# A change to a kernel

A Trainium2 kernel in raw Bass. Each change is traced through the code before it is run; then its result is given, and at the end why.

## The inputs

From the reference program:

~~~python
kernel_name = 'mk_adaln_ffn_d2_seqx_r4_22bd80'
~~~

The reference program's inputs, by name, type and shape:

~~~text
x: float32 [32, 64, 1024]
itok_B_0_15: int32 [32]
itok_B_3_7: int32 [32]
L0_cond_weights: float32 [16, 64, 64]
L0_ffn_lora_A: float32 [8, 16, 1024]
L0_ffn_lora_B: float32 [8, 1024, 16]
L0_ffn_W: float32 [1024, 1024]
L0_ffn_bias: float32 [1024]
L0_ffn_lora_weights: float32 [8]
L1_cond_A: float32 [8, 1024, 16]
L1_cond_B: float32 [8, 16, 1024]
L1_ffn_gate_codes: int32 [2752, 1024]
L1_ffn_gate_scales: float32 [2752, 16]
L1_ffn_up_codes: int32 [2752, 1024]
L1_ffn_up_scales: float32 [2752, 16]
L1_ffn_down_codes: int32 [1024, 2752]
L1_ffn_down_scales: float32 [1024, 43]
~~~

## The kernel

This version passes the check below. Parts that the changes do not touch are left out, as marked.

~~~python
from contextlib import ExitStack
import numpy as np
import concourse.bass as bass
from concourse import mybir
F32 = mybir.dt.float32
F32R = mybir.dt.float32r
I32 = mybir.dt.int32
ALU = mybir.AluOpType
ACT = mybir.ActivationFunctionType
ds = bass.ds
NF4 = [-1.0, -0.6961928009986877, -0.5250730514526367, -0.39491748809814453, -0.28444138169288635,
       -0.18477343022833234, -0.09105003625154495, 0.0, 0.07958029955625534, 0.16093020141124725,
       0.24611230194568634, 0.33791524171829224, 0.44070982933044434, 0.5626170039176941,
       0.7229568362236023, 1.0]
MID = 8
UPPER = [(0.08134990185499191, 0.07958029955625534), (0.0918029248714447, 0.06250645220279694),
         (0.12190713733434677, -0.046918708831071854), (0.2770431339740753, -0.9393019676208496)]
LOWER = [(0.09105003625154495, 0.09105003625154495), (0.09966794401407242, 0.11423040181398392),
         (0.1301555186510086, 0.2558600902557373), (0.30380719900131226, 1.430457592010498)]
LINES = [UPPER[1], LOWER[0], LOWER[1], UPPER[2], LOWER[2], UPPER[3], LOWER[3]]
NLINES = len(LINES)
TAKEN_BY = [1, 2, 2, 3, 4, 5, 6]
COMBOS = 7
def check_lines():
    for code, level in enumerate(NF4):
        at = [np.float32(np.float64(code - MID) * m + c) for m, c in UPPER + LOWER]
        at[0] = np.float32(np.float32(code - MID) * np.float32(UPPER[0][0])) + np.float32(UPPER[0][1])
        up, low = max(0.0, *at[:4]), min(0.0, *at[4:])
        assert np.float32(up + low) == np.float32(level)
def adaln_ffn(nc, x, cond_id, adapter_id, cond_w, lora_a, lora_b, w0, bias0, lora_w, ad_a, ad_b,
              gate_codes, gate_scales, up_codes, up_scales, down_codes, down_scales, out):
    check_lines()
    SAMPLES, CH, D = x.shape
    P = 128
    ROWS = SAMPLES * CH
    NT = ROWS // P
    PER = P // CH
    DC = D // P
    HALF = 512
    NCOND = cond_w.shape[0]
    NAD, RANK, _ = ad_b.shape
    NR = NAD * RANK
    LORA_SCALE = 32 / lora_a.shape[1]
    HID = gate_codes.shape[0]
    BLK = D // gate_scales.shape[1]
    SB = gate_scales.shape[1]
    DSB = down_scales.shape[1]
    CHUNKS = HID // P
    REM = HID - CHUNKS * P
    G = 3
    GROUPS = CHUNKS // G
    NB = ROWS // HALF
    TPB = HALF // P
    ITER_A = 7
    UPI = 2 * CHUNKS // ITER_A
    TAIL_U = 2 * CHUNKS
    DOWN_U = TAIL_U + 1
    assert NR == P and 2 * REM == P and GROUPS * G == CHUNKS and ITER_A * UPI == TAIL_U
    assert UPI == 6 and NT == 2 * ITER_A + 2 and GROUPS % 2 == 1 and BLK == 64 and RANK == 16
    RING = 4
    x_rows = x.rearrange("s c d -> (s c) d")
    out_rows = out.rearrange("s c d -> (s c) d")
    x1_dram = nc.dram_tensor("x1_scratch", [ROWS, D], F32, kind="Internal").ap()
    ga_hi_dram = nc.dram_tensor("ga_hi_scratch", [CHUNKS + 1, P, 2 * P], F32, kind="Internal").ap()
    ga_lo_dram = nc.dram_tensor("ga_lo_scratch", [CHUNKS + 1, P, 2 * P], F32, kind="Internal").ap()
    with ExitStack() as ctx:
        def sb(name, shape, dt, where=ctx):
            return where.enter_context(nc.sbuf_tensor(name, shape, dt))
        def sem(name):
            return ctx.enter_context(nc.semaphore(name))
        ident = sb("ident", [P, P], F32)
        mid = sb("mid", [P, 1], I32)
        one = sb("one", [P, 1], F32)
# ... lines 74 to 84 left out
        cond_bd = sb("cond_bd", [P, NT, P], F32, phase_a)
        ring_more = sb("ring_more", [P, NLINES - RING, D], F32, phase_a)
        val_more = sb("val_more", [P, D], F32, phase_a)
        codes_more = sb("codes_more", [P, D], I32, phase_a)
        ad_at = sb("ad_at", [P, DC, NAD, RANK], F32, phase_a)
        wt = sb("wt", [P, 2, DC, P], F32, phase_a)
        xs = sb("xs", [P, 2, D], F32, phase_a)
        y_hi = sb("y_hi", [P, DC, P], F32R, phase_a)
        y_lo = sb("y_lo", [P, DC, P], F32R, phase_a)
        x1s = sb("x1s", [P, D], F32, phase_a)
        x1t = sb("x1t", [P, DC, P], F32, phase_a)
        ad_bt = sb("ad_bt", [P, DC, P], F32, phase_a)
        bias_b = sb("bias_b", [P, D], F32, phase_a)
        ga_hi = sb("ga_hi", [P, 2 * P], F32R, phase_a)
        ga_lo = sb("ga_lo", [P, 2 * P], F32R, phase_a)
        la = sb("la", [P, D], F32, phase_a)
        lb = sb("lb", [P, NAD, DC, RANK], F32, phase_a)
        gu_scales = sb("gu_scales", [P, CHUNKS + 1, 2, SB], F32, phase_a)
        lw = sb("lw", [P, NAD], F32, phase_a)
        cond_ids = sb("cond_ids", [1, SAMPLES], I32, phase_a)
        ad_ids = sb("ad_ids", [P, SAMPLES], I32, phase_a)
        part_i = sb("part_i", [P, 1], I32, phase_a)
        part_ad = sb("part_ad", [P, 1], I32, phase_a)
        part_f = sb("part_f", [P, 1], F32, phase_a)
        lbt = val_more[:, :]
        ad_braw = val[:, 1, :]
        ad_araw = ring[:, 1, :].rearrange("p (n q r) -> p n q r", n=NAD, q=DC)
        lbq = ring[:, 0, :].rearrange("p (q n r) -> p q n r", n=NAD, q=DC)
        ga_f = la[:, 0:2 * P]
        bx_f = la[:, 2 * P:3 * P]
        w_chunk = [x1s[:, :].rearrange("p (q j) -> p q j", q=DC), x1t[:, :, :]]
        phase_a.close()
        acc = sb("acc", [P, NT, D], F32)
        st_hi = sb("st_hi", [P, G + 1, 2, P], F32R)
        st_lo = sb("st_lo", [P, G + 1, 2, P], F32R)
        wd_hi = sb("wd_hi", [P, 2, G, D], F32R)
        wd_lo = sb("wd_lo", [P, 2, G, D], F32R)
        in_hi = sb("in_hi", [P, 2, G, HALF], F32R)
        in_lo = sb("in_lo", [P, 2, G, HALF], F32R)
        inter = sb("inter", [P, 2, HALF], F32)
        ps_y = ctx.enter_context(nc.psum_tensor("ps_y", [P, D], F32))
        ps_z = ctx.enter_context(nc.psum_tensor("ps_z", [P, D], F32))
        ps_t = ctx.enter_context(nc.psum_tensor("ps_t", [P, D], F32))
        ps_g = ctx.enter_context(nc.psum_tensor("ps_g", [P, HALF], F32))
        ps_u = ctx.enter_context(nc.psum_tensor("ps_u", [P, HALF], F32))
        ps_o = [ps_y, ps_z]
        ids_in = sem("ids_in")
        ad_ids_in = sem("ad_ids_in")
# ... lines 133 to 138 left out
        bd_in = [sem(f"bd_in{k}") for k in range(PER)]
        w_in = [sem(f"w_in{k}") for k in range(2)]
        x_in = [sem(f"x_in{k}") for k in range(2)]
        codes_in = [sem(f"codes_in{k}") for k in range(3)]
        down_codes_in = [sem(f"down_codes_in{k}") for k in range(2)]
        stage_in = [sem(f"stage_in{k}") for k in range(G + 1)]
        acc_in = [sem(f"acc_in{k}") for k in range(NB)]
        x1_out = sem("x1_out")
        ga_out = sem("ga_out")
        out_done = sem("out_done")
        consts_ready = sem("consts_ready")
        ident_ready = sem("ident_ready")
        bd_zeroed = sem("bd_zeroed")
        part_ready = sem("part_ready")
        mask_step = sem("mask_step")
        lw_ready = sem("lw_ready")
        ad_at_ready = sem("ad_at_ready")
        lb_scaled = sem("lb_scaled")
        setup_t = sem("setup_t")
        setup_evac = sem("setup_evac")
        we_mm = sem("we_mm")
        we_hi_ready = sem("we_hi_ready")
        we_lo_ready = sem("we_lo_ready")
        shifted = sem("shifted")
        lines = sem("lines")
        combo = sem("combo")
        summed = sem("summed")
        scaled = sem("scaled")
        t_done = sem("t_done")
        wt_ready = sem("wt_ready")
        ga_mm = sem("ga_mm")
        ga_evac = sem("ga_evac")
        ga_step = sem("ga_step")
        ga_split = sem("ga_split")
        y_mm = sem("y_mm")
        y_hi_ready = sem("y_hi_ready")
# ... lines 175 to 193 left out
        LAST = GROUPS - 1
        def is_last(g):
            return isinstance(g, int) and g == LAST
        def chunks_of(g):
            return G + 1 if is_last(g) else G
        def rows_of(k):
            return REM if k == G else P
        def chunk_no(g, b, k):
            return NB * G * g + chunks_of(g) * b + k
        def chunk_slot(g, b, k):
            return (chunks_of(g) * b + k) % 2
        def next_chunk(g, b, k):
            if k < 0 or (b == NB - 1 and is_last(g)):
                return None
            then = (g, b + 1, k) if b < NB - 1 else (g + 1, 0, k)
            return then if k < chunks_of(then[0]) else None
        def next_unit(g, b):
            if is_last(g) or b < 0:
                return None
            return b if b < G or is_last(g + 1) else None
        def par_of(g, k):
            return (g + k) % 2
        def gate_up_banks(g, b, k):
            if b > 0 or not isinstance(g, int) or g > 0 or k == 0:
                return ps_g[:, :], ps_u[:, :]
            return ps_o[k % 2][:, 0:HALF], ps_o[k % 2][:, HALF:D]
        def half_slot(parts, more, b, k, rows):
            if k == G:
                return more[0:rows, 1, 1, (b % 2) * HALF:(b % 2 + 1) * HALF]
            return parts[0:rows, b % 2, k, :]
        def load_conds(eng, m, halves, signals):
            for half in halves:
                cid = eng.value_load(cond_ids[0:1, ds(PER * m + half, 1)], min_val=0, max_val=NCOND - 1)
                eng.dma_start(cond_bd[half * CH:(half + 1) * CH, ds(m, 1), half * CH:(half + 1) * CH],
                              cond_w[ds(cid, 1), :, :].rearrange("a c e -> c a e")).then_inc(signals[half], 16)
        def val_slot(n3):
            return val_more[:, :] if n3 == 2 else val[:, n3, :]
        def codes_slot(n3):
            return codes_more[:, :] if n3 == 2 else codes[:, n3, :]
        def line_slot(k, own):
            return ring_more[:, k - RING, :] if own and k >= RING else ring[:, k % RING, :]
        def wait(eng, semaphore, count):
            if not isinstance(count, int) or count > 0:
                eng.wait_ge(semaphore, count)
        block = ctx.enter_context(nc.Block())
        @block.sync
        def _(sp):
            def load_x(tile, slot):
                if not isinstance(tile, int) or tile > 1:
                    sp.wait_ge(y_mm, tile - 1)
                    sp.wait_ge(xb_ready, tile - 1)
                sp.dma_start(xs[:, slot, :], x_rows[ds(tile * P, P), :]).then_inc(x_in[slot], 16)
            def load_gu(n, slot, up, chunk):
                if not isinstance(n, int) or n > 2:
                    sp.wait_ge(lines, NLINES * (n - 2) + 1)
                sp.dma_start(codes_slot(slot), (up_codes if up else gate_codes)[ds(chunk * P, P), :]
                             ).then_inc(codes_in[slot], 16)
            def load_down(n, slot, col, width, count, signal):
                sp.wait_ge(lines, count)
                sp.dma_start(codes[:, slot, :].rearrange("p (t i) -> p t i", t=DC)[:, :, 0:width],
                             down_codes.rearrange("(t p) i -> p t i", p=P)[:, :, ds(col, width)]
                             ).then_inc(signal, 16)
            def load_down_chunk(c, behind_a=0, width=P):
                n, par = DOWN_U + c, 1 - c % 2 if isinstance(c, int) else None
                load_down(n, par, c * P, width, NLINES * (n - 1) + behind_a, down_codes_in[par])
            def store_x1(tile):
                sp.wait_ge(x1_ready, tile + 1)
                sp.dma_start(x1_dram[ds(tile * P, P), :], x1s[:, :]).then_inc(x1_out, 16)
            def store_ga(chunk):
                sp.wait_ge(ga_split, chunk + 1)
                for src, dst in ((ga_hi, ga_hi_dram), (ga_lo, ga_lo_dram)):
                    sp.dma_start(dst[ds(chunk, 1), :, :].rearrange("a p n -> p a n"),
                                 src[:, :].bitcast(F32).rearrange("p (a n) -> p a n", a=1)
                                 ).then_inc(ga_out, 16)
# ... lines 268 to 277 left out
            load_x(1, 1)
            def iteration(i, first=False, last=False):
                for s in range(UPI):
                    n = UPI * i + s + 3
                    if not last or s < UPI // 2:
                        load_gu(n, s % 3, (s + 1) % 2, G * i + (s + 3) // 2)
                    elif s == UPI // 2:
                        sp.wait_ge(lines, NLINES * (n - 2) + 1)
                        for half, src in enumerate((gate_codes, up_codes)):
                            sp.dma_start(codes[half * REM:(half + 1) * REM, 0, :], src[CHUNKS * P:HID, :]
                                         ).then_inc(codes_in[0], 16)
                    elif s == UPI // 2 + 1:
                        load_down(n, 1, 0, P, NLINES * (n - 2) + 1, codes_in[1])
                    if s == 1 and not first:
                        store_ga(G * i - 1)
                    if s % 3 == 2:
                        load_x(2 * i + 2 + s // 3, s // 3)
                        store_x1(2 * i + s // 3)
                    if s == 3:
                        store_ga(G * i)
                    if s == 5:
                        store_ga(G * i + 1)
# ... lines 300 to 327 left out
        def _(pool):
            pool.memset(ident[:, :], 0.0).then_inc(ident_ready, 1)
            pool.wait_ge(ident_ready, 1)
            pool.affine_select(out=ident[:, :], in_=ident[:, :], compare_op=ALU.not_equal, fill=1.0, base=0,
                               pattern=[[-1, P]], channel_multiplier=1).then_inc(ident_ready, 1)
            pool.iota(part_i[:, :], pattern=[[0, 1]], base=0, channel_multiplier=1).then_inc(part_ready, 1)
            def shift(slot, signal, loads):
                pool.wait_ge(signal, 16 * loads)
                pool.tensor_tensor(codes_slot(slot), codes_slot(slot), mid[:, :].to_broadcast([P, D]), ALU.subtract
                                   ).then_inc(shifted, 1)
            def shift_down(par, loads):
                shift(par, down_codes_in[par], loads)
            def scale(n, par, slot, scales, blocks=None):
                v = val_slot(slot)
                pool.wait_ge(combo, COMBOS * (n + 1))
                pool.tensor_tensor(v, v, lower[:, par, :], ALU.add).then_inc(summed, 1)
                pool.wait_ge(summed, n + 1)
                b = v.rearrange("p (b j) -> p b j", j=BLK) if blocks is None else blocks(v)
                pool.tensor_tensor(b, b, scales, ALU.mult).then_inc(scaled, 1)
            def gu_scale(chunk, kind):
                return gu_scales[:, ds(chunk, 1), kind, :].rearrange("p a b -> p (a b)").unsqueeze(2
                                 ).to_broadcast([P, SB, BLK])
            def add_bias(tile, slot, i):
                pool.wait_ge(x_in[slot], 16 * (i + 1))
                wait(pool, x1_out, 16 * tile)
                wait(pool, x1t_mm, tile)
                pool.tensor_tensor(x1s[:, :], xs[:, slot, :], bias_b[:, :], ALU.add).then_inc(xb_ready, 1)
            def split_ga(chunk):
                pool.wait_ge(ga_evac, chunk + 1)
                wait(pool, ga_out, 32 * chunk)
                pool.tensor_tensor(ga_hi[:, :], ga_f, one[:, :].to_broadcast([P, 2 * P]), ALU.mult
                                   ).then_inc(ga_step, 1)
                pool.wait_ge(ga_step, chunk + 1)
                pool.tensor_tensor(ga_lo[:, :], ga_f, ga_hi[:, :].bitcast(F32), ALU.subtract
                                   ).then_inc(ga_split, 1)
            def split_bx(tile):
                hi, lo = bx_hi[:, ds(tile * P, P)], bx_lo[:, ds(tile * P, P)]
                pool.wait_ge(bx_masked, tile + 1)
                pool.tensor_tensor(hi, bx_f, one[:, :].to_broadcast([P, P]), ALU.mult
                                   ).then_inc(bx_step, 1)
                pool.wait_ge(bx_step, tile + 1)
                pool.tensor_tensor(lo, bx_f, hi.bitcast(F32), ALU.subtract).then_inc(bx_split, 1)
            def iteration(i, first=False, last=False):
                for s in range(UPI):
                    n, par = UPI * i + s, s % 2
                    if s % 3 == 1 and (s > 1 or not first):
                        add_bias(2 * i + s // 3, s // 3, i)
                    slot = (s + 2) % 3
                    shift(slot, codes_in[slot], 2 * i + (s + 2) // 3 + 1 + (last and s == UPI - 2))
                    if s == 5 or (s == 2 and not first):
                        split_bx(2 * i + s // 3 - 1)
                    if s % 2 == 1 and (s > 1 or not first):
                        split_ga(G * i + s // 2 - 1)
                    scale(n, par, s % 3, gu_scale(G * i + s // 2, par))
                    if first and s == 1:
                        pool.wait_ge(bias_in, 16)
                        pool.wait_ge(we_mm, DC)
                        add_bias(0, 0, 0)
            pool.memset(mid[:, :], MID).then_inc(consts_ready, 1)
# ... lines 387 to 394 left out
            pool.wait_ge(scales_in, 16 * 5)
            iteration(0, first=True)
            with pool.Fori(1, ITER_A - 1) as i:
                iteration(i)
            iteration(ITER_A - 1, last=True)
            def scale_down(c, par):
                scale(DOWN_U + c, par, par, d_scales[:, :, ds(2 * c, 2)].unsqueeze(3).to_broadcast([P, DC, 2, BLK]),
                      lambda v: v.rearrange("p (t b j) -> p t b j", t=DC, j=BLK))
# ... lines 403 to 420 left out
                    scale_down(2 * j + 1 + par, par)
            shift_down(0, (CHUNKS + 1) // 2)
            scale_down(CHUNKS - 2, 0)
            scale_down(CHUNKS - 1, 1)
            scale(DOWN_U + CHUNKS, 0, 0, d_scales[:, :, DSB - 1:DSB].to_broadcast([P, DC, BLK]),
                  lambda v: v.rearrange("p (t j) -> p t j", t=DC)[:, :, 0:REM])
        @block.scalar
        def _(act):
            act.dma_start(lb[:, :, :, :].rearrange("p n q r -> p n (q r)"),
                          lora_b.rearrange("n (p q) r -> p n (q r)", p=P)).then_inc(lora_in, 16)
            act.dma_start(lw[:, :], lora_w.partition_broadcast(P)).then_inc(lora_in, 16)
            act.dma_start(la[:, :], lora_a.rearrange("n r d -> (n r) d")).then_inc(lora_in, 16)
            w_qj = w0.rearrange("(p q) j -> p q j", p=P)
            def load_w(jc):
                if jc >= 2:
                    act.wait_ge(we_mm, jc - 1)
                act.dma_start(w_chunk[jc % 2], w_qj[:, :, jc * P:(jc + 1) * P]).then_inc(w_in[jc % 2], 16)
            load_w(0)
            load_w(1)
            act.dma_start(ad_araw.rearrange("p n q r -> p n (q r)"),
                          ad_a.rearrange("n (p q) r -> p n (q r)", p=P)).then_inc(ad_a_in, 16)
            act.dma_start(ad_braw, ad_b.rearrange("n r d -> (n r) d")).then_inc(ad_b_in, 16)
            act.dma_start(ad_ids[:, :], adapter_id.partition_broadcast(P)).then_inc(ad_ids_in, 16)
            act.dma_start(bias_b[:, :], bias0.partition_broadcast(P)).then_inc(bias_in, 16)
            for kind, src in enumerate((gate_scales, up_scales)):
                act.dma_start(gu_scales[:, 0:CHUNKS, kind, :],
                              src[0:CHUNKS * P, :].rearrange("(c p) b -> p c b", p=P)).then_inc(scales_in, 16)
                act.dma_start(gu_scales[kind * REM:(kind + 1) * REM, CHUNKS, 0, :], src[CHUNKS * P:HID, :]
                              ).then_inc(scales_in, 16)
            act.dma_start(d_scales[:, :, :], down_scales.rearrange("(t p) b -> p t b", p=P)
                          ).then_inc(scales_in, 16)
            def line(n, k, slot, own=True):
                if k == 0:
                    act.wait_ge(shifted, n + 1)
                if own:
                    wait(act, combo, COMBOS * (n - 1) + TAKEN_BY[k] + 1)
                elif k >= RING:
                    act.wait_ge(combo, COMBOS * n + TAKEN_BY[k - RING] + 1)
                else:
                    before = max(j for j in range(NLINES) if j % RING == k)
                    act.wait_ge(combo, COMBOS * (n - 1) + TAKEN_BY[before] + 1)
                slope, at_mid = LINES[k]
                act.activation(line_slot(k, own), codes_slot(slot), ACT.Copy, bias=at_mid, scale=slope
                               ).then_inc(lines, 1)
            def some_lines(n, slot, ks, own=True):
                for k in ks:
                    line(n, k, slot, own)
            def evac_t(n, par):
                act.wait_ge(t_done, n + 1)
                wait(act, ga_mm, n - 1)
                act.activation(wt[:, par, :, :], ps_t[:, :].rearrange("p (q i) -> p q i", q=DC), ACT.Copy
                               ).then_inc(wt_ready, 1)
            def evac_y(tile):
                act.wait_ge(y_mm, tile + 1)
                wait(act, z_mm, tile)
                act.activation(y_hi[:, :, :].rearrange("p q t -> p (q t)"), ps_y[:, :], ACT.Copy
                               ).then_inc(y_hi_ready, 1)
            def evac_x1t(tile):
                act.wait_ge(x1t_mm, tile + 1)
                wait(act, bx_mm, tile)
                act.activation(x1t[:, :, :].rearrange("p q t -> p (q t)"), ps_z[:, :], ACT.Copy
                               ).then_inc(x1t_ready, 1)
            def evac_ga(chunk):
                act.wait_ge(ga_mm, 2 * chunk + 2)
                wait(act, ga_split, chunk)
                act.activation(ga_f, ps_g[:, 0:2 * P], ACT.Copy).then_inc(ga_evac, 1)
            act.wait_ge(setup_t, 1)
            act.activation(lbt, ps_t[:, :], ACT.Copy).then_inc(setup_evac, 1)
            act.wait_ge(ad_at_ready, 1)
            early = [(n, k) for n in range(3) for k in range(NLINES)]
            for jc in range(DC):
                for n, k in early[2 * jc:2 * jc + 2]:
                    line(n, k, n)
                if jc + 2 < DC:
                    load_w(jc + 2)
                act.wait_ge(we_mm, jc + 1)
                act.activation(we_hi[:, jc, :].rearrange("j (p q) -> j q p", q=DC),
                               ps_o[1 - jc % 2][:, :].rearrange("j (q p) -> j q p", q=DC), ACT.Copy
                               ).then_inc(we_hi_ready, 1)
                if jc == 2:
                    act.wait_ge(setup_t, 2)
                    act.activation(ad_bt[:, :, :].rearrange("p q t -> p (q t)"), ps_t[:, :], ACT.Copy
                                   ).then_inc(setup_evac, 1)
            evac_y(0)
            for n, k in early[2 * DC:]:
                line(n, k, n)
            def iteration(i, first=False):
                for s in range(1 if first else 0, UPI):
                    n, par, tile = UPI * i + s, s % 2, 2 * i + s // 3
                    if first and s == 1:
                        evac_t(0, 0)
                        continue
                    some_lines(n + 1, (s + 1) % 3, range(2))
                    if s == 3 or (s == 0 and not first):
                        evac_x1t(tile - 1)
                    some_lines(n + 1, (s + 1) % 3, range(2, 5))
                    if s % 2 == 1 and (s > 1 or not first):
                        evac_ga(G * i + s // 2 - 1)
                    if s % 3 == 2:
                        evac_y(tile + 1)
                    some_lines(n + 1, (s + 1) % 3, range(5, NLINES))
                    evac_t(n - 1, 1 - par)
            iteration(0, first=True)
            with act.Fori(1, ITER_A) as i:
                iteration(i)
            def stage(g, k):
                chunk = G * g + k
                for dst, src in ((st_hi, ga_hi_dram), (st_lo, ga_lo_dram)):
                    act.dma_start(dst[:, k:k + 1, :, :].bitcast(F32).rearrange("p a m i -> p a (m i)"),
                                  src[ds(chunk, 1), :, :].rearrange("a p n -> p a n")).then_inc(stage_in[k], 16)
            def silu(g, b, k):
                q, rows = chunk_no(g, b, k), rows_of(k)
                act.wait_ge(gu_mm, q + 1)
                wait(act, in_lo_ready, q - 1)
                act.activation(inter[0:rows, chunk_slot(g, b, k), :], gate_up_banks(g, b, k)[0][0:rows, :], ACT.Silu
                               ).then_inc(silu_ready, 1)
            def inter_hi(g, b, k):
                q, rows = chunk_no(g, b, k), rows_of(k)
                act.wait_ge(inter_ready, q + 1)
                act.activation(half_slot(in_hi, wd_hi, b, k, rows), inter[0:rows, chunk_slot(g, b, k), :], ACT.Copy
                               ).then_inc(in_hi_ready, 1)
            def evac_wd(n, gpar, k):
                act.wait_ge(t_done, n + 1)
                act.activation(wd_hi[:, gpar, k, :], ps_t[:, :], ACT.Copy).then_inc(wd_hi_ready, 1)
            some_lines(DOWN_U, 1, range(2))
            evac_x1t(NT - 3)
            some_lines(DOWN_U, 1, range(2, NLINES))
            evac_t(TAIL_U - 1, 1)
            evac_ga(CHUNKS - 1)
            some_lines(DOWN_U + 1, 0, range(2), own=False)
            evac_t(TAIL_U, 0)
            evac_y(NT - 1)
            some_lines(DOWN_U + 1, 0, range(2, RING), own=False)
            evac_x1t(NT - 2)
            act.wait_ge(ga_mm, TAIL_U + 1)
# ... lines 556 to 558 left out
            act.activation(ga_f[:, P + REM:2 * P], ps_g[:, 0:REM], ACT.Copy).then_inc(ga_evac, 1)
            some_lines(DOWN_U + 1, 0, range(RING, NLINES), own=False)
            evac_wd(DOWN_U, 0, 0)
            some_lines(DOWN_U + 2, 1, range(RING), own=False)
            act.wait_ge(ga_out, 32 * (CHUNKS + 1))
            for k in range(G):
                stage(0, k)
            stage(LAST, G)
            some_lines(DOWN_U + 2, 1, range(RING, NLINES), own=False)
            evac_wd(DOWN_U + 1, 0, 1)
            evac_x1t(NT - 1)
# ... lines 570 to 610 left out
        def _(dve):
# ... lines 612 to 629 left out
            dve.tensor_scalar(mask[:, :], ad_ids[:, :], part_f[:, 0:1], None, ALU.is_equal
                              ).then_inc(mask_step, 1)
            def combine(n, par, slot, ops, own=True):
                up, low = val_slot(slot), lower[:, par, :]
                for op in ops:
                    if op == 0:
                        dve.wait_ge(shifted, n + 1)
                        wait(dve, t_done, n - 2 if own else n - 1)
                        slope, at_mid = UPPER[0]
                        ins = dve.tensor_scalar(up, codes_slot(slot), slope, at_mid, ALU.mult, ALU.add)
                    else:
                        k = TAKEN_BY.index(op)
                        dve.wait_ge(lines, NLINES * n + k + (2 if op == 2 else 1))
                        if op == 2:
                            wait(dve, summed, n - 1)
                        else:
                            dve.wait_ge(combo, COMBOS * n + (1 if op == 1 else op - 1))
                        line = line_slot(k, own)
                        if op == 1:
                            ins = dve.scalar_tensor_tensor(out=up, in0=up, scalar=0.0, in1=line,
                                                           op0=ALU.max, op1=ALU.max)
                        elif op == 2:
                            ins = dve.scalar_tensor_tensor(out=low, in0=line, scalar=0.0, in1=line_slot(k + 1, own),
                                                           op0=ALU.min, op1=ALU.min)
                        elif op % 2 == 1:
                            ins = dve.tensor_tensor(up, up, line, ALU.max)
                        else:
                            ins = dve.tensor_tensor(low, low, line, ALU.min)
                    ins.then_inc(combo, 1)
            early = [(n, op) for n in range(2) for op in range(COMBOS)]
            for jc in range(DC):
                for n, op in early[2 * jc:2 * jc + 2]:
                    if (n, op) == (1, 0):
                        dve.wait_ge(setup_t, 2)
                    combine(n, n, n, (op,))
                dve.wait_ge(we_hi_ready, jc + 1)
                dve.tensor_tensor(we_lo[:, jc, :].rearrange("j (p q) -> j q p", q=DC),
                                  ps_o[1 - jc % 2][:, :].rearrange("j (q p) -> j q p", q=DC),
                                  we_hi[:, jc, :].bitcast(F32).rearrange("j (p q) -> j q p", q=DC),
                                  ALU.subtract).then_inc(we_lo_ready, 1)
            def low_y(tile):
                dve.wait_ge(y_hi_ready, tile + 1)
                dve.tensor_tensor(y_lo[:, :, :].rearrange("p q t -> p (q t)"), ps_y[:, :],
                                  y_hi[:, :, :].bitcast(F32).rearrange("p q t -> p (q t)"), ALU.subtract
                                  ).then_inc(y_lo_ready, 1)
            def sum_x1(tile):
                dve.wait_ge(z_mm, tile + 1)
                dve.wait_ge(xb_ready, tile + 1)
                dve.tensor_tensor(x1s[:, :], ps_z[:, :], x1s[:, :], ALU.add).then_inc(x1_ready, 1)
            def mask_bx(tile):
                dve.wait_ge(bx_mm, tile + 1)
                wait(dve, bx_split, tile)
                dve.tensor_tensor(bx_f.rearrange("p (s c) -> p s c", c=CH),
                                  ps_u[:, 0:P].rearrange("p (s c) -> p s c", c=CH),
                                  mask[:, ds(PER * tile, PER)].unsqueeze(2).to_broadcast([P, PER, CH]), ALU.mult
                                  ).then_inc(bx_masked, 1)
            def iteration(i, first=False):
                for s in range(2 if first else 0, UPI):
                    n, par, tile = UPI * i + s, s % 2, 2 * i + s // 3
                    combine(n, par, s % 3, (0, 1))
                    if s == 3 or (s == 0 and not first):
                        low_y(tile)
                    combine(n, par, s % 3, range(2, 6))
                    if s == 4 or (s == 1 and not first):
                        mask_bx(tile - 1)
                    if s % 3 == 2:
                        sum_x1(tile)
                    combine(n, par, s % 3, (6,))
            dve.wait_ge(mask_step, 3)
            low_y(0)
            iteration(0, first=True)
            with dve.Fori(1, ITER_A) as i:
                iteration(i)
            def product(g, b, k):
                q, rows, slot = chunk_no(g, b, k), rows_of(k), chunk_slot(g, b, k)
                dve.wait_ge(silu_ready, q + 1)
                dve.tensor_tensor(inter[0:rows, slot, :], gate_up_banks(g, b, k)[1][0:rows, :], inter[0:rows, slot, :], ALU.mult
                                  ).then_inc(inter_ready, 1)
            def product_low(g, b, k):
                q, rows, slot = chunk_no(g, b, k), rows_of(k), chunk_slot(g, b, k)
                dve.wait_ge(in_hi_ready, q + 1)
                dve.tensor_tensor(half_slot(in_lo, wd_lo, b, k, rows), inter[0:rows, slot, :],
                                  half_slot(in_hi, wd_hi, b, k, rows).bitcast(F32), ALU.subtract).then_inc(in_lo_ready, 1)
            def low_wd(n, gpar, k):
                dve.wait_ge(wd_hi_ready, n - DOWN_U + 1)
                dve.tensor_tensor(wd_lo[:, gpar, k, :], ps_t[:, :], wd_hi[:, gpar, k, :].bitcast(F32), ALU.subtract
                                  ).then_inc(wd_lo_ready, 1)
            combine(TAIL_U, 0, 0, (0, 1))
            low_y(NT - 2)
            combine(TAIL_U, 0, 0, range(2, COMBOS))
            combine(DOWN_U, 1, 1, (0, 1))
            combine(DOWN_U, 1, 1, range(2, 6))
            mask_bx(NT - 3)
            combine(DOWN_U, 1, 1, (6,))
            sum_x1(NT - 2)
            low_y(NT - 1)
            combine(DOWN_U + 1, 0, 0, range(4), own=False)
            mask_bx(NT - 2)
            combine(DOWN_U + 1, 0, 0, range(4, COMBOS), own=False)
            dve.wait_ge(xb_ready, NT)
            low_wd(DOWN_U, 0, 0)
            combine(DOWN_U + 2, 1, 1, range(3), own=False)
            sum_x1(NT - 1)
            combine(DOWN_U + 2, 1, 1, range(3, COMBOS), own=False)
            mask_bx(NT - 1)
            low_wd(DOWN_U + 1, 0, 1)
            def accumulate(g, t, first):
                r = NT * g + t
                if first and t % TPB == 0:
                    dve.wait_ge(acc_in[t // TPB], 16)
                dve.wait_ge(down_mm, r + 1)
                dve.tensor_tensor(acc[:, t, :], ps_o[t % 2][:, :], acc[:, t, :], ALU.add).then_inc(added, 1)
            def group(g, gpar, first=False):
                n0 = DOWN_U + G * (g + 1)
                if is_last(g):
                    low_wd(DOWN_U + CHUNKS, 1, 0)
                for b in range(NB):
                    now, before = next_unit(g, b), next_unit(g, b - 1)
                    for s, ops in enumerate(((0, 1, 2), (3, 4), (5,), (6,)) if b < G else
                                            ((0, 1, 2), (3, 4, 5, 6), (), ())):
                        work = next_chunk(g, b, s - 1)
                        if work:
                            product(*work)
                        if now is not None:
                            combine(n0 + now, par_of(gpar, now), par_of(gpar, now), ops, own=False)
                        if work:
                            product_low(*work)
                        if s == TPB - 1 and before is not None:
                            low_wd(n0 + before, 1 - gpar, before)
                        accumulate(g, TPB * b + s, first)
                    work = next_chunk(g, b, G)
                    if work:
# ... lines 762 to 769 left out
            product_low(0, 0, 2)
            group(0, 0, first=True)
            group(1, 1)
            with dve.Fori(1, 2) as j:
                group(2 * j, 0)
                group(2 * j + 1, 1)
            for g in range(4, GROUPS):
                group(g, g % 2)
        @block.tensor
        def _(pe):
            pe.wait_ge(ident_ready, 2)
            pe.wait_ge(lb_scaled, 1)
            for q in range(DC):
                ins = pe.transpose(ps_t[:, q * P:(q + 1) * P], lbq[:, q, :, :].rearrange("p n r -> p (n r)"), ident[:, :])
            ins.then_inc(setup_t, 1)
            pe.wait_ge(setup_evac, 1)
            for jc in range(DC):
                if jc >= 2:
                    pe.wait_ge(we_lo_ready, jc - 1)
                ps = ps_o[1 - jc % 2]
                for h in range(2):
                    pe.matmul(ps[:, h * HALF:(h + 1) * HALF], la[:, jc * P:(jc + 1) * P],
                              val_more[:, h * HALF:(h + 1) * HALF], start=True, stop=False)
                pe.wait_ge(w_in[jc % 2], 16 * (jc // 2 + 1))
                for q in range(DC):
                    ins = pe.matmul(ps[:, q * P:(q + 1) * P], w_chunk[jc % 2][:, q, :], ident[:, :],
                                    start=False, stop=q % 4 == 3)
                ins.then_inc(we_mm, 1)
                if jc == 1:
                    pe.wait_ge(ad_b_in, 16)
                    for q in range(DC):
                        ins = pe.transpose(ps_t[:, q * P:(q + 1) * P], val[:, 1, q * P:(q + 1) * P], ident[:, :])
                    ins.then_inc(setup_t, 1)
            def cond_y(tile, slot, loads):
                pe.wait_ge(x_in[slot], 16 * loads)
                wait(pe, y_lo_ready, tile)
                for jc in range(DC):
                    ins = pe.matmul(ps_y[:, jc * P:(jc + 1) * P], xs[:, slot, jc * P:(jc + 1) * P],
                                    cond_bd[:, ds(tile, 1), :].rearrange("p a n -> p (a n)"),
                                    start=True, stop=True)
                ins.then_inc(y_mm, 1)
            def ffn_z(tile, part):
                if part == 0:
                    pe.wait_ge(y_lo_ready, tile + 1)
                    wait(pe, x1t_ready, tile)
                for jc in range(part * DC // 2, (part + 1) * DC // 2):
                    for p, (y, w) in enumerate(((y_hi, we_hi), (y_hi, we_lo), (y_lo, we_hi))):
                        for h in range(2):
                            ins = pe.matmul(ps_z[:, h * HALF:(h + 1) * HALF], y[:, jc, :],
                                            w[:, jc, h * HALF:(h + 1) * HALF],
                                            start=jc == 0 and p == 0, stop=jc == DC - 1 and p == 2)
                if part == 1:
                    ins.then_inc(z_mm, 1)
            def turn_x1(tile):
                pe.wait_ge(x1_ready, tile + 1)
                for q in range(DC):
                    ins = pe.transpose(ps_z[:, q * P:(q + 1) * P], x1s[:, q * P:(q + 1) * P], ident[:, :])
                ins.then_inc(x1t_mm, 1)
            def adapter_bx(tile):
                pe.wait_ge(x1t_ready, tile + 1)
                wait(pe, bx_masked, tile)
                for q in range(DC):
                    ins = pe.matmul(ps_u[:, 0:P], ad_bt[:, q, :], x1t[:, q, :], start=q == 0, stop=q == DC - 1)
                ins.then_inc(bx_mm, 1)
            def turn_unit(n, slot):
                pe.wait_ge(scaled, n + 1)
                wait(pe, wt_ready, n)
                v = val_slot(slot).rearrange("i (p q) -> i q p", q=DC)
                for q in range(DC):
                    ins = pe.transpose(ps_t[:, q * P:(q + 1) * P], v[:, q, :], ident[:, :])
                ins.then_inc(t_done, 1)
            def adapter_ga(n, par, chunk):
                pe.wait_ge(wt_ready, n + 1)
                if par == 0:
                    wait(pe, ga_evac, chunk)
                for q in range(DC):
                    ins = pe.matmul(ps_g[:, par * P:(par + 1) * P], ad_at[:, q, :, :].rearrange("p n r -> p (n r)"), wt[:, par, q, :],
                                    start=q == 0, stop=q == DC - 1)
                ins.then_inc(ga_mm, 1)
            def iteration(i, first=False):
                for s in range(UPI):
                    n, par, tile, part = UPI * i + s, s % 2, 2 * i + s // 3, s % 3
                    if s > 1 or not first:
                        adapter_ga(n - 2, par, G * i + s // 2 - 1)
                    if s > 0 or not first:
                        turn_unit(n - 1, (s - 1) % 3)
                    if part < 2:
                        ffn_z(tile, part)
                    if part == 0 and (s > 0 or not first):
                        adapter_bx(tile - 1)
                    if part == 1:
                        cond_y(tile + 1, 1 - s // 3, i + 1 + s // 3)
                    if part == 2:
                        turn_x1(tile)
            pe.wait_ge(bd_first_in, 16 * PER)
            pe.wait_ge(we_lo_ready, DC)
            cond_y(0, 0, 1)
            pe.wait_ge(ad_at_ready, 1)
            pe.wait_ge(setup_evac, 2)
            for half in range(PER):
                pe.wait_ge(bd_in[half], 16 * (NT - 1))
            iteration(0, first=True)
            with pe.Fori(1, ITER_A) as i:
                iteration(i)
            def turn_down(n, par):
                pe.wait_ge(scaled, n + 1)
                wait(pe, wd_lo_ready, n - DOWN_U)
                for t in range(DC):
                    ins = pe.transpose(ps_t[:, t * P:(t + 1) * P], val[:, par, t * P:(t + 1) * P], ident[:, :])
                ins.then_inc(t_done, 1)
            adapter_ga(TAIL_U - 2, 0, CHUNKS - 1)
            ffn_z(NT - 2, 0)
            turn_unit(TAIL_U - 1, 2)
            adapter_bx(NT - 3)
            adapter_ga(TAIL_U - 1, 1, CHUNKS - 1)
            ffn_z(NT - 2, 1)
            turn_unit(TAIL_U, 0)
            cond_y(NT - 1, 1, NT // 2)
            adapter_ga(TAIL_U, 0, CHUNKS)
            turn_x1(NT - 2)
            pe.wait_ge(wt_ready, DOWN_U)
            turn_down(DOWN_U, 1)
            ffn_z(NT - 1, 0)
            adapter_bx(NT - 2)
            ffn_z(NT - 1, 1)
            turn_down(DOWN_U + 1, 0)
            turn_x1(NT - 1)
            adapter_bx(NT - 1)
            def gate_up(g, b, k):
                q = chunk_no(g, b, k)
                if b == 0:
                    loads = 1 if k == G else g + 1
                    pe.wait_ge(stage_in[k], 32 * loads)
                if not isinstance(g, int) or q >= G:
                    pe.wait_ge(silu_ready, q)
                    pe.wait_ge(inter_ready, q)
                cols = slice(b * HALF, (b + 1) * HALF)
                for m, ps in enumerate(gate_up_banks(g, b, k)):
                    for p, (w, v) in enumerate(((st_hi, bx_hi), (st_hi, bx_lo), (st_lo, bx_hi))):
                        ins = pe.matmul(ps, w[:, k, m, :], v[:, cols], start=p == 0, stop=p == 2)
                ins.then_inc(gu_mm, 1)
            def down(g, b, s, gpar):
                t = TPB * b + s
                if s == 0:
                    pe.wait_ge(in_lo_ready, chunk_no(g, b, G - 1) + 1)
                if s == 0 and b == 0:
                    pe.wait_ge(wd_lo_ready, G * (g + 1))
                wait(pe, added, NT * g + t - 1)
                for k in range(chunks_of(g)):
                    rows, wpar, wk = (REM, 1, 0) if k == G else (P, gpar, k)
                    if k == G and s == 0:
                        pe.wait_ge(in_lo_ready, chunk_no(g, b, k) + 1)
                        pe.wait_ge(wd_lo_ready, CHUNKS + 1)
                    for p, (v, vmore, w) in enumerate(((in_hi, wd_hi, wd_hi), (in_hi, wd_hi, wd_lo),
                                                       (in_lo, wd_lo, wd_hi))):
                        for h in range(2):
                            ins = pe.matmul(ps_o[t % 2][:, h * HALF:(h + 1) * HALF],
                                            half_slot(v, vmore, b, k, rows)[:, s * P:(s + 1) * P],
                                            w[0:rows, wpar, wk, h * HALF:(h + 1) * HALF],
                                            start=k == 0 and p == 0, stop=k == chunks_of(g) - 1 and p == 2)
                ins.then_inc(down_mm, 1)
            def group(g, gpar):
                n0 = DOWN_U + G * (g + 1)
# ... lines 933 to 957 left out
_INS = ["x", "itok_B_0_15", "itok_B_3_7", "L0_cond_weights", "L0_ffn_lora_A", "L0_ffn_lora_B", "L0_ffn_W",
        "L0_ffn_bias", "L0_ffn_lora_weights", "L1_cond_A", "L1_cond_B", "L1_ffn_gate_codes",
        "L1_ffn_gate_scales", "L1_ffn_up_codes", "L1_ffn_up_scales", "L1_ffn_down_codes", "L1_ffn_down_scales"]
def kernel(**inputs):
# ... lines 962 to 967 left out
    for name in _INS:
        a = _np.ascontiguousarray(inputs[name])
        arrays[f"in_{name}"] = a
        args.append(nc.dram_tensor(f"in_{name}", a.shape, _mybir.dt.from_np(a.dtype), kind="ExternalInput").ap())
    shape = inputs["x"].shape
    out = nc.dram_tensor("out", shape, _mybir.dt.float32, kind="ExternalOutput").ap()
# ... lines 974 to 977 left out
~~~

## The check

Each version is built for the chip and then run in the instruction-level simulator with its race detector on. The run must end, and the outputs must be finite and agree with the reference within bounds. A version can fail by a data race, a semaphore race, a deadlock, NaN or inf, wrong values, a read of memory that it has not written, or a refusal by the build. The simulator fills memory that was never written with NaN and refuses most reads of bytes that still belong to an earlier tile.

## Change 1, to the kernel above

~~~diff
--- before.py
+++ after.py
@@ -106,7 +106,7 @@
         part_i = sb("part_i", [P, 1], I32, phase_a)
         part_ad = sb("part_ad", [P, 1], I32, phase_a)
         part_f = sb("part_f", [P, 1], F32, phase_a)
-        lbt = val_more[:, :]
+        lbt = wt[:, 1, :, :].rearrange("p q t -> p (q t)")
         ad_braw = val[:, 1, :]
         ad_araw = ring[:, 1, :].rearrange("p (n q r) -> p n q r", n=NAD, q=DC)
         lbq = ring[:, 0, :].rearrange("p (q n r) -> p q n r", n=NAD, q=DC)
@@ -156,6 +156,7 @@
         lb_scaled = sem("lb_scaled")
         setup_t = sem("setup_t")
         setup_evac = sem("setup_evac")
+        w_read = sem("w_read")
         we_mm = sem("we_mm")
         we_hi_ready = sem("we_hi_ready")
         we_lo_ready = sem("we_lo_ready")
@@ -433,7 +434,7 @@
             w_qj = w0.rearrange("(p q) j -> p q j", p=P)
             def load_w(jc):
                 if jc >= 2:
-                    act.wait_ge(we_mm, jc - 1)
+                    act.wait_ge(w_read, jc - 1)
                 act.dma_start(w_chunk[jc % 2], w_qj[:, :, jc * P:(jc + 1) * P]).then_inc(w_in[jc % 2], 16)
             load_w(0)
             load_w(1)
@@ -501,15 +502,18 @@
                     act.wait_ge(setup_t, 2)
                     act.activation(ad_bt[:, :, :].rearrange("p q t -> p (q t)"), ps_t[:, :], ACT.Copy
                                    ).then_inc(setup_evac, 1)
+            evac_t(0, 0)
+            for n, k in early[2 * DC:-1]:
+                line(n, k, n)
             evac_y(0)
-            for n, k in early[2 * DC:]:
-                line(n, k, n)
+            line(*early[-1], 2)
+            evac_t(1, 1)
             def iteration(i, first=False):
-                for s in range(1 if first else 0, UPI):
+                if first:
+                    some_lines(3, 0, range(NLINES))
+                    evac_y(1)
+                for s in range(3 if first else 0, UPI):
                     n, par, tile = UPI * i + s, s % 2, 2 * i + s // 3
-                    if first and s == 1:
-                        evac_t(0, 0)
-                        continue
                     some_lines(n + 1, (s + 1) % 3, range(2))
                     if s == 3 or (s == 0 and not first):
                         evac_x1t(tile - 1)
@@ -656,12 +660,12 @@
                         else:
                             ins = dve.tensor_tensor(low, low, line, ALU.min)
                     ins.then_inc(combo, 1)
-            early = [(n, op) for n in range(2) for op in range(COMBOS)]
+            early = [(n, op) for n in range(3) for op in range(COMBOS)]
             for jc in range(DC):
                 for n, op in early[2 * jc:2 * jc + 2]:
                     if (n, op) == (1, 0):
                         dve.wait_ge(setup_t, 2)
-                    combine(n, n, n, (op,))
+                    combine(n, n % 2, n, (op,))
                 dve.wait_ge(we_hi_ready, jc + 1)
                 dve.tensor_tensor(we_lo[:, jc, :].rearrange("j (p q) -> j q p", q=DC),
                                   ps_o[1 - jc % 2][:, :].rearrange("j (q p) -> j q p", q=DC),
@@ -684,7 +688,7 @@
                                   mask[:, ds(PER * tile, PER)].unsqueeze(2).to_broadcast([P, PER, CH]), ALU.mult
                                   ).then_inc(bx_masked, 1)
             def iteration(i, first=False):
-                for s in range(2 if first else 0, UPI):
+                for s in range(4 if first else 0, UPI):
                     n, par, tile = UPI * i + s, s % 2, 2 * i + s // 3
                     combine(n, par, s % 3, (0, 1))
                     if s == 3 or (s == 0 and not first):
@@ -696,7 +700,12 @@
                         sum_x1(tile)
                     combine(n, par, s % 3, (6,))
             dve.wait_ge(mask_step, 3)
+            combine(2, 0, 2, range(2, 5))
             low_y(0)
+            combine(2, 0, 2, range(5, COMBOS))
+            combine(3, 1, 0, range(COMBOS))
+            sum_x1(0)
+            low_y(1)
             iteration(0, first=True)
             with dve.Fori(1, ITER_A) as i:
                 iteration(i)
@@ -782,18 +791,23 @@
             for q in range(DC):
                 ins = pe.transpose(ps_t[:, q * P:(q + 1) * P], lbq[:, q, :, :].rearrange("p n r -> p (n r)"), ident[:, :])
             ins.then_inc(setup_t, 1)
+            def add_w(jc):
+                pe.wait_ge(w_in[jc % 2], 16 * (jc // 2 + 1))
+                for q in range(DC):
+                    ins = pe.matmul(ps_o[1 - jc % 2][:, q * P:(q + 1) * P], w_chunk[jc % 2][:, q, :], ident[:, :],
+                                    start=q % 4 == 0, stop=False)
+                ins.then_inc(w_read, 1)
+            add_w(0)
+            add_w(1)
             pe.wait_ge(setup_evac, 1)
             for jc in range(DC):
                 if jc >= 2:
                     pe.wait_ge(we_lo_ready, jc - 1)
-                ps = ps_o[1 - jc % 2]
+                    add_w(jc)
                 for h in range(2):
-                    pe.matmul(ps[:, h * HALF:(h + 1) * HALF], la[:, jc * P:(jc + 1) * P],
-                              val_more[:, h * HALF:(h + 1) * HALF], start=True, stop=False)
-                pe.wait_ge(w_in[jc % 2], 16 * (jc // 2 + 1))
-                for q in range(DC):
-                    ins = pe.matmul(ps[:, q * P:(q + 1) * P], w_chunk[jc % 2][:, q, :], ident[:, :],
-                                    start=False, stop=q % 4 == 3)
+                    ins = pe.matmul(ps_o[1 - jc % 2][:, h * HALF:(h + 1) * HALF], la[:, jc * P:(jc + 1) * P],
+                                    wt[:, 1, 4 * h:4 * (h + 1), :].rearrange("p q t -> p (q t)"),
+                                    start=False, stop=True)
                 ins.then_inc(we_mm, 1)
                 if jc == 1:
                     pe.wait_ge(ad_b_in, 16)
@@ -847,27 +861,34 @@
                                     start=q == 0, stop=q == DC - 1)
                 ins.then_inc(ga_mm, 1)
             def iteration(i, first=False):
-                for s in range(UPI):
+                for s in range(3 if first else 0, UPI):
                     n, par, tile, part = UPI * i + s, s % 2, 2 * i + s // 3, s % 3
-                    if s > 1 or not first:
+                    if s > 3 or not first:
                         adapter_ga(n - 2, par, G * i + s // 2 - 1)
-                    if s > 0 or not first:
-                        turn_unit(n - 1, (s - 1) % 3)
+                    turn_unit(n - 1, (s - 1) % 3)
                     if part < 2:
                         ffn_z(tile, part)
-                    if part == 0 and (s > 0 or not first):
+                    if part == 0:
                         adapter_bx(tile - 1)
                     if part == 1:
                         cond_y(tile + 1, 1 - s // 3, i + 1 + s // 3)
                     if part == 2:
                         turn_x1(tile)
+            pe.wait_ge(setup_evac, 2)
+            turn_unit(0, 0)
             pe.wait_ge(bd_first_in, 16 * PER)
             pe.wait_ge(we_lo_ready, DC)
             cond_y(0, 0, 1)
             pe.wait_ge(ad_at_ready, 1)
-            pe.wait_ge(setup_evac, 2)
+            adapter_ga(0, 0, 0)
+            turn_unit(1, 1)
+            ffn_z(0, 0)
+            ffn_z(0, 1)
             for half in range(PER):
                 pe.wait_ge(bd_in[half], 16 * (NT - 1))
+            cond_y(1, 1, 1)
+            adapter_ga(1, 1, 0)
+            turn_x1(0)
             iteration(0, first=True)
             with pe.Fori(1, ITER_A) as i:
                 iteration(i)
~~~

### Trace

1. Diff in order:
   - `lbt` moves from `val_more` to `wt[:,1]`.
   - New semaphore `w_read`; `load_w` waits on it instead of `we_mm`.
   - Scalar: `evac_t(0,0)`, the last unit-2 lines, `evac_y(0)` and `evac_t(1,1)` are reordered; steps 0-2 of the first iteration become unit-3 lines plus `evac_y(1)`.
   - Vector: early ops reach unit 2; the rest of units 2 and 3, `low_y(0)`, `sum_x1(0)` and `low_y(1)` go before the first iteration, which starts at s=4.
   - Tensor: `add_w` issues the W matmuls before the `la` matmuls (ps_y/ps_z); its first iteration starts at s=3 with earlier work hoisted.
   - Shapes: D=1024, DC=8, CHUNKS=21, NT=16.

2. Does `wt[:,1]` hold `lbt` long enough? Scalar writes it after `setup_t`>=1 and signals `setup_evac`. PE waits `setup_evac`>=1 before the first `la` matmul. The slices `4*h:4*(h+1)` give 512 contiguous columns, the same columns as before. The next writer is `evac_t(1,1)`, which waits `t_done`>=2. That comes from `turn_unit(1,1)`, issued on PE after all eight `la` passes, and matmuls finish in program order per the Trainium skill's TensorE page. `evac_t(0,0)` writes only `wt[:,0]`. The lifetime holds.

3. Does splitting the accumulation lose a term? `add_w(0)` writes ps_z, `add_w(1)` ps_y. `start=q%4==0` fires at q=0 (columns 0-511, one bank) and q=4 (the other). The Trainium skill's PSUM page says a first matmul clears the written bits of its whole bank over the written quadrants, and a later one without the flag overwrites where the bit is clear. So q=1..3 and 5..7 overwrite, even over NaN. All outputs have 128 partitions. The `la` matmuls, `start=False`, then find every bit set and add. No other start hits that bank in between: `add_w(1)` and the `ps_t` transposes use other banks.

4. Is bank reuse ordered? For jc=2, `add_w(2)` follows `we_lo_ready`>=1. Vector signals that after reading ps_z, itself after `we_hi_ready`>=1, so both readers are finished. For jc=7 the wait is `we_lo_ready`>=6, covering jc=5 on ps_y. No collision.

5. Can the loads overwrite a W chunk or race on `w_in`? `load_w(2)` waits `w_read`>=1, signalled by the last matmul of `add_w(0)`, which itself waited `w_in[0]`>=16. `load_w(7)` waits `w_read`>=6. Increments on each `w_in` are serialized this way. For a cycle: `load_w(4)`, at Scalar jc=2, needs `add_w(2)`, which needs Vector jc=0, `we_hi` of Scalar jc=0 and `load_w(2)`, also issued at jc=0. All are earlier. In the middle, `load_w(6)` at jc=4 needs `add_w(4)`, hence `we_lo_ready` 3 from jc=2. No cycle.

6. Vector early ops: indices 14 and 15 are (2,0) and (2,1), at jc=7. Op 0 waits `shifted`>=3; Pool makes that shift at s=0 before `scale(0)`, with no PE dependence there. Its target `val_more` no longer holds `lbt`. Op 1 waits `lines`>=15; Scalar line (2,0) is issued at its own jc=7, before `we_mm`, needing combo 9; line (2,1) needs 10. Fourteen combos exist by then. `n % 2` gives unit 2 the lower slot 0, but op 2 comes later and waits `summed`>=1.

7. Hoisted PE prefix. `turn_unit(0,0)` needs `scaled`>=1; `setup_evac`>=2 has freed ps_t. Pool's `scale(0)` needs combo 7, reached at Vector jc=3. `adapter_ga(0)` needs `wt_ready` 1 from `evac_t(0,0)`, placed before `evac_y(0)`. `turn_unit(1,1)` needs `scaled` 2, combo 14, reached at jc=6, and `wt_ready`>=1. `ffn_z(0)` needs `y_lo_ready` 1.

8. Could Vector block `low_y(0)`? Ops 2-4 of unit 2 need lines 17, 18 and 19. Scalar issues lines 17-20 (combo needs 10-13) after `evac_t(0,0)` and before `evac_y(0)`. Then ops 5 and 6 need lines 20 and 21; line 21 follows `evac_y(0)` and needs combo 14. `evac_t(1,1)` needs `t_done` 2, which does not need `low_y`. This chain drains.

9. Unit 3: Scalar lines need `shifted`>=4 and combos 16, 17, 17, 18, 19, 20, 21; unit 2 ends at 21. Pool's shift of unit 3 at s=1 needs the load released by `lines`>=8. Vector op 0 needs `t_done`>=1 before overwriting val slot 0; op 2 needs `summed`>=2. So combo 28 is reachable without later PE work.

10. `sum_x1(0)` needs `z_mm` 1 and `xb_ready` 1; Pool's `add_bias(0)` waits `we_mm`>=8, so x1s no longer holds W. `evac_y(1)` needs `y_mm` 2 from `cond_y(1,1,1)` and `z_mm` 1, so y_hi is free. `cond_y(1)` waits `y_lo_ready`>=1 and, just before it, `bd_in`; tile 0 still waits `bd_first_in`. `adapter_ga(1,1,0)` gets `wt_ready` 2 and shares the ps_g bank with the finished group 0; a start clears bits, not data. `turn_x1(0)` waits `x1_ready` 1.

11. Joining iteration 0: PE s=3 does `turn_unit(2,2)`, `ffn_z(1,0)` and `adapter_bx(0)`; s=4 does `adapter_ga(2,0,1)` with `ga_evac`>=1. Scalar s=3 does unit-4 lines, `evac_x1t(0)`, `evac_ga(0)` at `ga_mm` 2, and `evac_t(2,0)`. Vector s=4 starts unit 4 with `shifted` 5 and `t_done` 2, then `mask_bx(0)`. Each unit and tile is handled exactly once. Pool s=3 waits `ga_evac` 1, whose Scalar predecessors need only `shifted` 5, given at Pool s=2. Later iterations i=1..6 retain their old order.

12. Part of the setup on SP, Pool and Vector (with the `bd_in` loads) is left out; the printed Scalar queue issues none of them, and the PE wait for them only moved later.

13. Forecast: no fault was met. The riskiest access is `evac_t(1,1)` over `lbt`, closed by `t_done`>=2; next is the reliance on written bits in `add_w`, closed by `start=q%4==0`, one start per bank. A pass is expected.

Verdict before the run: it passes the check (chance of passing: 86 in 100).

### Result

The version passed the check.

## Why change 1 passed

A near version failed with a data race:

~~~text
RaceCondition: Single-core race (core 0)
WRITE(val_more) without proper synchronization with prior op READ(val_more) which is PE instruction #95, but this WRITE is only synchronized with PE instructions through #86.
Prior Instruction I-3919 :  PE Matmult out=[dt.float32@ps_y_set:[[1024, 128], [1, 512]]] in=[dt.float32@val_more_set:[[1024, 128], [1, 512]], dt.float32@la_set+896:[[1024, 128], [1, 128]]] start_tensor_calc=False stop_tensor_calc=True tile_size=(128, 128) tile_position=(0, 0) 
[cut]
~~~

From that version to this one:

~~~diff
--- before.py
+++ after.py
@@ -107,5 +107,5 @@
         part_ad = sb("part_ad", [P, 1], I32, phase_a)
         part_f = sb("part_f", [P, 1], F32, phase_a)
-        lbt = val_more[:, :]
+        lbt = wt[:, 1, :, :].rearrange("p q t -> p (q t)")
         ad_braw = val[:, 1, :]
         ad_araw = ring[:, 1, :].rearrange("p (n q r) -> p n q r", n=NAD, q=DC)
@@ -157,4 +157,5 @@
         setup_t = sem("setup_t")
         setup_evac = sem("setup_evac")
+        w_read = sem("w_read")
         we_mm = sem("we_mm")
         we_hi_ready = sem("we_hi_ready")
@@ -434,5 +435,5 @@
             def load_w(jc):
                 if jc >= 2:
-                    act.wait_ge(we_mm, jc - 1)
+                    act.wait_ge(w_read, jc - 1)
                 act.dma_start(w_chunk[jc % 2], w_qj[:, :, jc * P:(jc + 1) * P]).then_inc(w_in[jc % 2], 16)
             load_w(0)
@@ -794,6 +795,7 @@
                 pe.wait_ge(w_in[jc % 2], 16 * (jc // 2 + 1))
                 for q in range(DC):
-                    pe.matmul(ps_o[1 - jc % 2][:, q * P:(q + 1) * P], w_chunk[jc % 2][:, q, :], ident[:, :],
-                              start=q % 4 == 0, stop=False)
+                    ins = pe.matmul(ps_o[1 - jc % 2][:, q * P:(q + 1) * P], w_chunk[jc % 2][:, q, :], ident[:, :],
+                                    start=q % 4 == 0, stop=False)
+                ins.then_inc(w_read, 1)
             add_w(0)
             add_w(1)
@@ -805,5 +807,5 @@
                 for h in range(2):
                     ins = pe.matmul(ps_o[1 - jc % 2][:, h * HALF:(h + 1) * HALF], la[:, jc * P:(jc + 1) * P],
-                                    val_more[:, h * HALF:(h + 1) * HALF],
+                                    wt[:, 1, 4 * h:4 * (h + 1), :].rearrange("p q t -> p (q t)"),
                                     start=False, stop=True)
                 ins.then_inc(we_mm, 1)
~~~

The place most likely to break is the new early `combine(2, 0, 2, ...)`. With `range(3)`, Vector reaches `early` index 14, unit 2 op 0, at jc=7, and it writes `val_slot(2)`, which is `val_more`. Its `t_done` count is 0, so no wait is issued, and `we_hi_ready` 8 is waited for only afterwards. In the kernel before the change, unit 2 began in `iteration(0, first=True)`, after that wait.

`lbt = wt[:, 1, :, :]...` and the `la` matmuls' matching `wt` operand keep this version right. The next writer of `wt[:, 1]`, `evac_t(1, 1)`, waits `t_done` 2, signalled by `turn_unit(1, 1)` behind all `la` matmuls on PE.

The near version kept `lbt` in `val_more`. Its message names a PE matmul reading `val_more` and `la_set+896` (7 x 128, so jc=7) into `ps_y`. The write is likely unit 2 op 0. It is ordered only through #86. Eight `add_w(7)` matmuls and the first `la` matmul then make #95, which fits `we_mm` 7 at #86.

The rule is the message's: a write must be synchronized with the prior read. The code supplies the waits. The pass shows nothing about the chip.

The trace in hindsight. The forecast was right. Step 2 decided it, with step 6's "Its target `val_more` no longer holds `lbt`": together they cover the access that raced in the near version.

Step 11 is false in "whose Scalar predecessors need only `shifted` 5": before `evac_ga(0)` the unit-4 lines also wait `combo` 23, 24, 24, 25 and 26, `evac_x1t(0)` waits `x1t_mm` 1, and `evac_ga(0)` itself waits `ga_mm` 2. Those are fed by Pool work before s=3, so no cycle follows.

Step 12 notes that part of the setup is left out; step 6's count of shifts rests on it, since the shifts of units 0 and 1 are not printed. The pass settles, in the simulator, the doubts about the split accumulation, the `w_read` chain and the hoisted order.

To carry over. When a change moves ring-slot work earlier, list the setup data parked in that slot and check that its last reader is ordered before the first moved write; if the data moves instead, check the next writer of its new home.
